# A change to a kernel

A Trainium2 kernel in raw Bass. Each change is traced through the code before it is run; then its result is given, and at the end why.

## The inputs

From the reference program:

~~~python
kernel_name = 'mk_adj_preln_d2_adj_128_7e5ce6'
_drawn_inputs = setup_inputs
def setup_inputs(seed: int = 0):
    np.random.seed(seed)
    _w = jnp.asarray
    def _rec_inputs():
        import jax
        import jax.numpy as jnp
        _gk = jax.random.key(seed)
        x = -0.000929 + 1 * jax.random.normal(jax.random.fold_in(_gk, 1), (3327, 128), jnp.float32)
        _w = (1.0 + jnp.arange(3327, dtype=jnp.float32)) ** -0.5
        _w = _w / _w.mean()
        _pij = jnp.clip(0.00120228 * _w[:, None] * _w[None, :], 0.0, 1.0)
        _a = jax.random.uniform(jax.random.fold_in(_gk, 2), (3327, 3327)) < _pij
        _a = jnp.logical_or(_a, jnp.eye(3327, dtype=bool))
        _af = _a.astype(jnp.float32)
        _af = _af * jax.random.uniform(jax.random.fold_in(_gk, 3), (3327, 3327), jnp.float32, 0.05, 1)
        adj = _af
        return x, adj
    x, adj = _rec_inputs()
    def _L0_gnn_setup():
        import jax, jax.numpy as jnp
        import numpy as np
        N = 8192
        F = 128
        key = jax.random.key(seed)
        k1, k2, k3 = jax.random.split(key, 3)
        x = jax.random.normal(k1, (N, F), dtype=jnp.float32)
        adj = jax.random.uniform(k2, (N, N), dtype=jnp.float32)
        limit = float(np.sqrt(6.0 / (F + F)))
        weight = jax.random.uniform(k3, (F, F), dtype=jnp.float32, minval=-limit, maxval=limit)
        return {'x': x, 'adj': adj, 'weight': weight}
    _L0_gnn_all = _L0_gnn_setup()
    _L0_gnn_in = {k: v for k, v in _L0_gnn_all.items() if k in ('weight', )}
    del _L0_gnn_all
    def _L1_gnn_setup():
        import jax, jax.numpy as jnp
        import numpy as np
        N = 1024
        D = 128
        H = 8
        key = jax.random.key(seed)
        ks = jax.random.split(key, 7)
        s = (D * H) ** (-0.5)
        return {'x': jax.random.normal(ks[0], (N, D), dtype=jnp.float32), 'spatial_encoding': jax.random.normal(ks[1], (N, N), dtype=jnp.float32), 'edge_encoding': jax.random.normal(ks[2], (N, N), dtype=jnp.float32), 'Wq': jax.random.normal(ks[3], (D * H, D), dtype=jnp.float32) * s, 'Wk': jax.random.normal(ks[4], (D * H, D), dtype=jnp.float32) * s, 'Wv': jax.random.normal(ks[5], (D * H, D), dtype=jnp.float32) * s, 'Wo': jax.random.normal(ks[6], (D, D * H), dtype=jnp.float32) * s}
    _L1_gnn_all = _L1_gnn_setup()
    _L1_gnn_in = {k: v for k, v in _L1_gnn_all.items() if k in ('Wq', 'Wk', 'Wv', 'Wo', )}
    del _L1_gnn_all
    return {
        "x": x,
        "adj": adj,
        "L0_gnn_weight": _L0_gnn_in["weight"],
        "L1_gnn_Wq": _L1_gnn_in["Wq"],
        "L1_gnn_Wk": _L1_gnn_in["Wk"],
        "L1_gnn_Wv": _L1_gnn_in["Wv"],
        "L1_gnn_Wo": _L1_gnn_in["Wo"],
    }
def setup_inputs(seed=0):
    import zlib
    import numpy as np
    out = dict(_drawn_inputs(seed))
    spreads = {}
    factors = {'L1_gnn_Wq': 8.0, 'L1_gnn_Wk': 8.0, 'L1_gnn_Wv': 6.345, 'L1_gnn_Wo': 8.0}
    for name, (base, spread) in spreads.items():
        noise = np.random.default_rng([zlib.crc32(name.encode()), seed]).standard_normal(out[name].shape)
        drawn = base * np.exp(spread * noise) if base else spread * noise
        out[name] = jnp.asarray(drawn.astype(out[name].dtype))
    for name, factor in factors.items():
        out[name] = (out[name] * factor).astype(out[name].dtype)
    return out
~~~

## The kernel

This version passes the check below. Parts that the changes do not touch are left out, as marked.

~~~python
import concourse.bass as bass
from concourse import mybir
from contextlib import ExitStack
def graph_layers_kernel(nc, x, adj, w0, wq, wk, wv, wo, out):
    fp32 = mybir.dt.float32
    fp16 = mybir.dt.float16
    ACT = mybir.ActivationFunctionType
    ALU = mybir.AluOpType
    AX = mybir.AxisListType
    N, F = x.shape
    P = 128
    NT = (N + P - 1) // P
    NP = NT * P
    LAST = N - (NT - 1) * P
    H = wq.shape[0] // F
    HEADS = F
    GH = 8
    NG = HEADS // GH
    WB = 476
    NBL = (NP + WB - 1) // WB
    XC = 416
    XB = 64
    XG = 13
    LEAD = 264
# ... lines 25 to 31 left out
    CYCLE = len(ORDER)
    TURN = sum(step.count("x") for step in ORDER)
    HELD = 14
    FIRST = 24
    LATER = (1, 0, 1)
# ... lines 37 to 43 stand in the diff
    MAX_STEP = 64.0
    FAR = -1.0e30
    LOW = -3.0e38
    EPS = 1e-5
    def dram(name, shape, dt):
# ... lines 49 to 55 stand in the diff
    oh_t = dram("out_planes", (H + 1, GP), fp32)
    adj_last, adjT, v_rows = last_t.ap(), adjT_t.ap(), v_t.ap()
    x1_t = dram("x_after_0", (NP, F), fp32)
    x1_rows = x1_t.ap().rearrange("(t p) f -> p t f", p=P)
# ... lines 60 to 66 stand in the diff
    v_heads = bass.AP(v_t, 0, [[H, NP], [N * H, HEADS], [1, H]]).rearrange("(t p) d h -> p t d h", p=P)
# ... lines 68 to 74 stand in the diff
        wait(pool, ready, 1)
        pool.affine_select(out=tile, in_=tile, compare_op=ALU.not_equal, fill=1.0, base=0,
                           pattern=[[-1, n]], channel_multiplier=1).then_inc(done, 1)
    top = ExitStack()
    def wait(eng, sem, value):
        eng.wait_ge(sem, value)
    with top:
# ... lines 82 to 85 left out
        with ExitStack() as shared:
            sb, pb, sem = open_(shared)
            mq = [sb(f"mq{i}", [P, GH, 2 * P], fp16) for i in range(3)]
            mk = [sb(f"mk{i}", [P, GH, XC], fp16) for i in range(3)]
# ... lines 90 to 93 left out
            m_pln = [sb(f"m_pln{i}", [P, 2, 4, GH], fp16) for i in range(2)]
            m_tr = sb("m_tr", [P, 2, 32], fp16)
# ... lines 96 to 102 left out
            s_pc = sem("s_pc")
            s_mp = sem("s_mp")
            s_mr = sem("s_mr")
# ... lines 106 to 109 left out
            STEPS = NG * NBL * NT * 4
            JOBS = NG * NBL * NT
            UNITS = NG * XG * XB
            def first_key(c):
                return min(c * 2 * XC, N - 2 * XC)
            def max_bias(sp, x, gi):
                c, t = gi // 2, gi % 2
                rows, cols = slice(x * 256 + t * P, x * 256 + (t + 1) * P), slice(first_key(c), first_key(c) + 2 * XC)
                src = adj_last[:, cols] if 2 * x + t == NT - 1 else adj[rows, cols]
                sp.dma_start(adj_row[gi % 4][:], src).then_inc(s_ar[gi % 4], 16)
            def max_queries(sp, g, x, buf):
                cols = slice(x * 256, (x + 1) * 256)
                for rg in range(2):
                    base = 64 * rg
                    sp.dma_start(mq[buf][base:base + 8, :, :], q_heads[0:8, ds(g * GH, GH), cols]).then_inc(s_mq[buf], 16)
                    sp.dma_start(mq[buf][base + 8:base + 24, :, :], q_heads[0:16, ds(g * GH, GH), cols]).then_inc(s_mq[buf], 16)
            def max_keys(sp, g, c, buf):
                for rg in range(2):
                    base = 64 * rg
                    cols = slice(first_key(c) + rg * XC, first_key(c) + (rg + 1) * XC)
                    sp.dma_start(mk[buf][base:base + 16, :, :], k_heads[0:16, ds(g * GH, GH), cols]).then_inc(s_mk[buf], 16)
                    sp.dma_start(mk[buf][base + 16:base + 24, :, :], k_heads[0:8, ds(g * GH, GH), cols]).then_inc(s_mk[buf], 16)
# ... lines 132 to 135 left out
            def max_loads(sp, u):
# ... lines 137 to 144 left out
                if u % 64 == 10:
# ... lines 146 to 151 left out
                    if 0 <= x < UNITS // 64:
                        wait(sp, s_tr, x + 1)
                        if x % XG == 0 and x // XG >= 3:
                            wait(sp, s_mx, 64 * NBL * (x // XG - 2))
                        store_maxima(sp, x // XG % 3, x % XG)
            def max_planes(pool, xh, p):
                wait(pool, s_mr, xh + 1)
                nc.gpsimd.tensor_scalar(m_neg[:], m_full[p][:], -1.0 / MAX_STEP, None, ALU.mult).then_inc(s_pc, 1)
                nc.gpsimd.tensor_scalar(m_pln[p][:, :, 0, :], m_full[p][:].rearrange("p (t d) -> p t d", t=2), -1.0 / MAX_STEP, None, ALU.mult).then_inc(s_pc, 1)
                wait(pool, s_pc, xh * 3 + 2)
                nc.gpsimd.tensor_tensor(m_pln[p][:, :, 1, :], m_neg[:].rearrange("p (t d) -> p t d", t=2), m_pln[p][:, :, 0, :], ALU.subtract).then_inc(s_pc, 1)
                wait(pool, s_pc, xh * 3 + 3)
                nc.gpsimd.tensor_scalar(m_pln[p][:, :, 2:4, :], m_pln[p][:, :, 0:2, :], -1.0, None, ALU.mult).then_inc(s_mp, 1)
                wait(pool, s_mp, xh + 1)
            def max_reduce(dve, xh):
                dve.wait_ge(s_t, xh * 64 + 64)
                nc.vector.tensor_reduce(m_full[xh % 2][:], m_part[xh % 2][:].rearrange("p c a -> p a c"), AX.X, ALU.max).then_inc(s_mr, 1)
            def max_turn(dve, xh):
                dve.wait_ge(s_mp, xh + 1)
                dve.wait_ge(s_st, xh * 64 + 64)
                nc.vector.transpose(m_tr[:].rearrange("p a b -> p (a b)"), m_pln[xh % 2][:].rearrange("p t a d -> p (t a d)")).then_inc(s_tr, 1)
            def sweep(dve, v):
                xh, u = v // 64, v % 64
                gi, d = u // 8, u % 8
                c, t = gi // 2, gi % 2
                if d == 0:
                    dve.wait_ge(s_ar[gi % 4], xh * 32 + 16 * (gi // 4 + 1))
                dve.wait_ge(s_x[u % 2], xh * 32 + (u // 2 + 1))
                x_ = X[u % 2][:, :, 0:XC]
                nc.vector.tensor_tensor_reduce(out=swept[u % 2][:], in0=x_, in1=adj_row[gi % 4][:].rearrange("p (a b) -> p a b", a=2),
                                               scale=1.0, scalar=LOW, op0=ALU.add, op1=ALU.max,
                                               accum_out=m_part[xh % 2][:, c, GH * t + d:GH * t + d + 1]).then_inc(s_t, 1)
                if u == 1 and xh:
                    max_reduce(dve, xh - 1)
                if u == 6 and xh:
                    max_turn(dve, xh - 1)
            def maximum(pe, u, rg):
# ... lines 189 to 192 left out
                if rg == 1:
# ... lines 194 to 199 left out
                base = 64 * rg
                done = nc.tensor.matmul(X[u % 2][:, rg, 0:XC], mq[x % 3][base:base + XR, d, t * P:(t + 1) * P], mk[c % 3][base:base + XR, d, :], start=True, stop=True)
                if rg == 0:
                    done.then_inc(s_x[u % 2], 1)
            with ExitStack() as c1:
                sb, pb, sem = open_(c1)
                row = [sb(f"row{i}", [P, NP], fp32) for i in range(RB)]
                aT = [sb(f"aT{i}", [P, NT, P], fp32) for i in range(2)]
                xs = sb("xs", [P, NT, F], fp32)
                hn = sb("hn", [P, NT, F], fp32)
                wT = sb("wT", [F, 3, H * P], fp32)
# ... lines 211 to 217 stand in the diff
                upd_s = sb("upd_s", [P, F], fp32)
                h2 = sb("h2", [P, F], fp32)
                hT = [sb(f"hT{i}", [F, P], fp32) for i in range(2)]
                stats = sb("stats", [P, NT, 6], fp32)
                mv = sb("mv", [P, NT, 2], fp32)
                rstd = sb("rstd", [P, NT], fp32)
# ... lines 224 to 230 stand in the diff
                scales = sb("scales", [P, 2], fp32)
                wst = aT[1][:, 0:3 * H, :].rearrange("p (i h) f -> p i h f", h=H)
                w_sq = v_out[0]
                tr = [pb(f"tr{i}", [P, 512], fp32) for i in range(2)]
                pj = pb("pj", [P, 512], fp32)
                acc = pb("acc", [P, 512], fp32)
                agg, upd, hTp, wsum = acc[:, 0:P], pj[:, 0:P], pj[:, P:2 * P], pj[:, 2 * P:2 * P + 2]
# ... lines 238 to 241 left out
                s_cst = sem("s_cst")
# ... lines 243 to 266 left out
                s_rs2 = sem("s_rs2")
                s_h2 = sem("s_h2")
                s_ht = sem("s_ht")
# ... lines 270 to 278 stand in the diff
                s_ok = [sem(f"s_ok{i}") for i in range(2)]
                s_ov = [sem(f"s_ov{i}") for i in range(2)]
                s_xo = sem("s_xo")
                GROUPS = [(4 * i, min(4, NT - 4 * i)) for i in range((NT + 3) // 4)]
                GN = len(GROUPS)
# ... lines 284 to 292 left out
                def units_at(t, g):
                    if t < XT or t >= XT + EU // sum(UT):
                        return []
                    u = sum(UT) * (t - XT) + sum(UT[:g])
                    return range(u, u + UT[g])
                with nc.Block() as block:
                    @block.sync
                    def _(sp):
# ... lines 301 to 311 left out
                        for i in range(NT):
# ... lines 313 to 317 left out
                            if i == RB - 1:
                                sp.dma_start(w0s[:], w0[:, :]).then_inc(s_in, 16)
                                for j, rows in enumerate((wq.rearrange("(b h) f -> b h f", h=H), wk.rearrange("(b h) f -> b h f", h=H),
                                                          wv.rearrange("(j p) f -> p j f", p=P))):
                                    sp.dma_start(wst[:, j, :, :], rows).then_inc(s_w, 16)
                        for t in range(NT + 2):
                            if 1 <= t and t - 1 + RB < NT:
                                n = GN * t - 1
# ... lines 326 to 328 left out
                            if 1 <= t <= NT:
                                n = GN * t - 1
                                wait(sp, s_ev[n % 2], n // 2 + 1)
                                wait(sp, s_ev[1 - n % 2], (n - 1) // 2 + 1)
                                sp.dma_start(adjT_cols[:, :, (t - 1) * P:t * P], aT[(t - 1) % 2][:]).then_inc(s_at[(t - 1) % 2], 16)
# ... lines 334 to 348 stand in the diff
                                sp.dma_start(x1_rows[:, 0:NT - 1, :], xs[:, 0:NT - 1, :]).then_inc(s_xo, 16)
                            if t == NT + 1:
                                wait(sp, s_res, 2 * NT)
                                sp.dma_start(x1_rows[:, NT - 1:NT, :], xs[:, NT - 1:NT, :]).then_inc(s_xo, 16)
                            if t == XT - 1:
                                for s in range(2):
                                    wait(sp, s_oq[s], 16)
# ... lines 356 to 362 left out
                            for g in range(GN):
                                for u in units_at(t, g):
                                    max_loads(sp, u)
                        wait(sp, s_xo, 48)
                        for s in range(2):
                            wait(sp, s_at[s], 16 * (NT // 2))
                            wait(sp, s_oq[s], 16 * (NT // 2))
                            wait(sp, s_ok[s], 16 * (NT // 2))
                            wait(sp, s_ov[s], 16 * (NT // 2))
                    @block.gpsimd
                    def _(pool):
                        pool.memset(row[slot(NT - 1)][96:P, :], 0.0).then_inc(s_rp, 1)
                        wait(pool, s_rp, 1)
# ... lines 376 to 388 stand in the diff
                            pool.memset(mq[b][:], 0.0).then_inc(s_cst, 1)
                        wait(pool, s_lnv, 1)
                        nc.gpsimd.tensor_tensor(rstd[:], rstd[:], expo[:], ALU.pow).then_inc(s_rstd, 1)
                        wait(pool, s_wb, 2)
                        nc.gpsimd.tensor_tensor(base[:], base[:], power[:], ALU.pow).then_inc(s_wp, 1)
                        wait(pool, s_wp, 1)
                        nc.gpsimd.tensor_tensor(scales[:], base[:].rearrange("p (a b) -> p b a", a=2)[:, 0, :], base[:].rearrange("p (a b) -> p b a", a=2)[:, 1, :], ALU.mult).then_inc(s_wp, 1)
                        wait(pool, s_wp, 2)
                        nc.gpsimd.tensor_scalar(scales[:, 0:1], scales[:, 0:1], HALF_SCALE, None, ALU.mult).then_inc(s_wp, 1)
                        wait(pool, s_deg, NT + 1)
                        nc.gpsimd.tensor_tensor(dis[:], deg[:], expo[:], ALU.pow).then_inc(s_d, 1)
                        for t in range(1, NT + 1):
                            e = t - 1
# ... lines 402 to 418 stand in the diff
                    @block.scalar
                    def _(act):
                        for i in range(NT):
                            t = NT - 1 - i
                            s = slot(t)
                            for w in (0, 1):
                                if i == 8 + 2 * w:
                                    act.wait_ge(s_wp, 3)
                                    act.wait_ge(s_wt, w + 1)
                                    nc.scalar.activation(wT[:, w, :].rearrange("p (a b) -> p a b", a=2), X[w][:], ACT.Copy, scale=scales[:, w:w + 1]).then_inc(s_wc, 1)
                            if i == 12:
                                act.wait_ge(s_wt, 3)
                                nc.scalar.activation(wT[:, 2, :].rearrange("p (a b) -> p a b", a=2), X[0][:], ACT.Copy).then_inc(s_wc, 1)
# ... lines 432 to 434 left out
                        def project(t, i, h):
                            e, s, cols = t - 1, (t - 1) % 2, slice(512 * h, 512 * h + 512)
                            act.wait_ge(s_pj, 6 * e + 2 * i + h + 1)
# ... lines 438 to 448 stand in the diff
                                nc.scalar.activation(v_out[s][:, cols], pj[:], ACT.Copy).then_inc(s_vc, 1)
                        act.wait_ge(s_id, 1)
                        for t in range(NT + 1):
                            for g in range(GN):
                                if t < NT:
                                    n = GN * t + g
                                    if n % 2 == 0:
                                        g0, m = GROUPS[g]
                                        act.wait_ge(s_trp[0], n // 2 + 1)
                                        if g < 2 and t >= 2:
                                            act.wait_ge(s_at[t % 2], 16 * (t // 2))
                                            act.wait_ge(s_ag, GN * (t - 1))
                                        nc.scalar.activation(aT[t % 2][:, g0:g0 + m, :], tr[0][:, 0:m * P].rearrange("p (a b) -> p a b", b=P), ACT.Copy).then_inc(s_ev[0], 1)
                                if t >= 1 and g == 0:
                                    act.wait_ge(s_ag, GN * t)
                                    if t >= 3:
                                        act.wait_ge(s_u, t - 2)
                                    nc.scalar.activation(aggs[(t - 1) % 2][:], agg, ACT.Copy).then_inc(s_agc, 1)
# ... lines 467 to 469 left out
                    @block.vector
                    def _(dve):
# ... lines 472 to 483 left out
                        for i in range(2):
                            flat = wst[:, i, :, :].rearrange("p h f -> p (h f)")
                            link(nc.vector.tensor_tensor(w_sq[:], flat, flat, ALU.mult))
# ... lines 487 to 490 left out
                        for i in range(2):
                            nc.vector.tensor_scalar(base[:, 2 * i:2 * i + 2], wsum, 1e-30, None, ALU.add).then_inc(s_wb, 1)
# ... lines 493 to 502 left out
                        link(nc.vector.tensor_tensor(hn[:], xs[:], mv[:, :, 0:1].to_broadcast((P, NT, F)), ALU.subtract))
                        degree(NT - 8)
                        dve.wait_ge(s_rstd, 1)
                        link(nc.vector.tensor_tensor(hn[:], hn[:], rstd[:].unsqueeze(2).to_broadcast((P, NT, F)), ALU.mult))
# ... lines 507 to 513 left out
                        nc.vector.tensor_tensor(hn[:], hn[:], dis[:].unsqueeze(2).to_broadcast((P, NT, F)), ALU.mult).then_inc(s_h, 1)
                        def row_update(e):
                            dve.wait_ge(s_u, e + 1)
                            nc.vector.tensor_scalar(upd_s[:], upd, dis[:, e:e + 1], 0.0, ALU.mult, ALU.max).then_inc(s_res, 1)
# ... lines 518 to 523 left out
                        def row_norm(e):
# ... lines 525 to 527 left out
                            nc.vector.tensor_scalar(h2[:], xs[:, e, :], mv[:, e, 0:1], rstd[:, e:e + 1], ALU.subtract, ALU.mult).then_inc(s_h2, 1)
                        def row_turn(e):
                            dve.wait_ge(s_ht, e + 1)
                            if e >= 2:
                                dve.wait_ge(s_pj, 6 * (e - 1))
                            nc.vector.tensor_scalar(hT[e % 2][:], hTp, 0.0, None, ALU.max).then_inc(s_htc, 1)
# ... lines 534 to 540 stand in the diff
                                dve.wait_ge((s_oq, s_ok)[i][s], 16 * (e // 2))
                            part = (q_parts, k_parts)[i][s]
                            nc.vector.tensor_tensor(part[:, 1, cols], pj[:], part[:, 0, cols], ALU.subtract).then_inc(s_lo, 1)
                        for t in range(NT + 1):
                            for g in range(GN):
                                if t < NT:
                                    n = GN * t + g
                                    if n % 2 == 1:
                                        g0, m = GROUPS[g]
                                        dve.wait_ge(s_trp[1], n // 2 + 1)
                                        if g < 2 and t >= 2:
                                            dve.wait_ge(s_at[t % 2], 16 * (t // 2))
                                            dve.wait_ge(s_ag, GN * (t - 1))
# ... lines 554 to 566 left out
                                for u in units_at(t, g):
                                    sweep(dve, u)
                    @block.tensor
                    def _(pe):
                        pe.wait_ge(s_id, 1)
                        pe.wait_ge(s_w, 48)
                        for i in range(3):
                            if i == 2:
                                pe.wait_ge(s_wc, 1)
                            for h in range(H):
                                last = nc.tensor.transpose(X[i % 2][:, h // 4, (h % 4) * P:(h % 4 + 1) * P], wst[:, i, h, :], ident[:])
# ... lines 578 to 584 stand in the diff
                        pe.wait_ge(s_in, 48)
                        pe.wait_ge(s_h, 1)
                        def products(t, g):
                            g0, m = GROUPS[g]
                            n = GN * t + g
# ... lines 590 to 595 left out
                                last = nc.tensor.matmul(agg, hn[:, b, :], aT[t % 2][:, b, :], start=False, stop=(b == NT - 1))
                            last.then_inc(s_ag, 1)
                        def project(t, i, h):
                            e = t - 1
# ... lines 600 to 606 stand in the diff
                            else:
                                pe.wait_ge(s_lo, 4 * e + 2 * i + h)
                            nc.tensor.matmul(pj[:], hT[e % 2][:], wT[:, i, h * 512:(h + 1) * 512], start=True, stop=True).then_inc(s_pj, 1)
                        for t in range(NT + 1):
                            for g in range(GN):
                                if t < NT:
                                    n = GN * t + g
# ... lines 614 to 623 left out
                                for u in units_at(t, g):
                                    maximum(pe, u, 1)
                                    maximum(pe, u, 0)
                                if g == 0 and t >= 1:
                                    products(t - 1, GN - 1)
# ... lines 629 to 640 left out
            with ExitStack() as c4:
                sb, pb, sem = open_(c4)
                k_res = sb("k_res", [P, GH // 2, NP], fp16)
                q_blk = [sb(f"q_blk{i}", [P, GH // 2, WB], fp16) for i in range(2)]
# ... lines 645 to 650 left out
                s_set = sem("s_set")
# ... lines 652 to 657 left out
                s_ak = [sem(f"s_ak{i}") for i in range(AK)]
                s_pv = sem("s_pv")
                s_oc = sem("s_oc")
                s_os = [sem(f"s_os{i}") for i in range(2)]
# ... lines 662 to 667 stand in the diff
                def job_of(f):
                    i = f // 3 - OFF[f % 3]
                    return (3 * (i // 8) + f % 3, i % 8) if i >= 0 else (-1, 0)
                in_block = [sorted(((fill_of(NT * n + s, 4 * q + 3), s, q) for s in range(NT) for q in range(2))) for n in range(3)]
                at_rank = [[(s, q) for _, s, q in rows] for rows in in_block]
                rank_at = [{sq: r for r, sq in enumerate(rows)} for rows in at_rank]
# ... lines 674 to 696 left out
                def width(n):
                    return min(WB, NP - n % NBL * WB)
                AFTER = HELD + 2
                LATE = FIRST + 4
                CYCLES = -(-(STEPS + AFTER) // CYCLE)
# ... lines 702 to 704 left out
                step_of = {u: p for p in range(-LEAD, CYCLES * CYCLE + AFTER) for u in range(unit_at(p), unit_at(p + 1))}
                def maxima_needed(n):
                    return XG * (n // NBL) + -(-min((n % NBL + 1) * WB, NP) // (2 * P))
                def group_values(eng, g, piece, heads=range(GH)):
                    r0, r1 = PIECES[piece]
                    for h in heads:
                        eng.dma_start(v_pad[:, r0:r1, h, 16 * (h // 4):16 * (h // 4) + H],
                                      v_heads[:, r0:r1, ds(g * GH + h, 1), :].rearrange("p t d h -> p (t d) h")).then_inc(s_v[piece], 16)
                with nc.Block() as block:
                    @block.sync
                    def _(sp):
                        def group_keys(g, piece):
                            r0, r1 = PIECES[piece]
                            cols = slice(r0 * P, r1 * P)
# ... lines 719 to 728 stand in the diff
                            for rg in range(2):
                                base = 64 * rg
# ... lines 731 to 745 stand in the diff
                        def store_out(g, bl, par):
                            n = min(WB, N - bl * WB)
                            for d in range(GH):
                                row = 32 * (d % 4) + 16 * (d // 4)
                                sp.dma_start(o_heads[:, ds(g * GH + d, 1), bl * WB:bl * WB + n].rearrange("r d m -> r (d m)"), o_sb[par][row:row + H + 1, 0:n]).then_inc(s_os[par], 16)
                        def tick(p):
# ... lines 752 to 756 left out
                            if p >= 4 and p % 4 == 0 and p // 4 + AK - 1 < JOBS:
                                j = p // 4 + AK - 1
                                wait(sp, s_b[(j - AK) % 3], (j - AK) // 3 + 1)
                                keys_bias(j % NT, j // NT % NBL, j % AK)
                            for n in range(max(p // 104, 1), p // 104 + 4):
                                if n >= NG * NBL:
                                    continue
                                if p == 104 * (n - 1) + 12:
                                    if n >= 2:
                                        fills_done(NT * (n - 1) - 1)
                                    queries(n // NBL, n % NBL, n % 2)
                                if p == max(step_of[64 * maxima_needed(n) + 15], 104 * (n - 1) + 13):
# ... lines 769 to 772 left out
                                    load_maxima(n // NBL % 3, n % NBL, n % 2)
                            for g in (p // (104 * NBL), p // (104 * NBL) + 1):
                                if g < 1 or g >= NG:
                                    continue
                                for piece, (r0, r1) in enumerate(PIECES):
                                    j = NT * (NBL * g - 1) + r1 - 1
                                    if p == 4 * j + 15:
                                        fills_done(j)
                                        group_keys(g, piece)
                                    if p == AFTER + 2 * rank_of(j, 1) + 5:
                                        wait(sp, s_pv, 2 * rank_of(j, 1) + 2)
                                        group_values(sp, g, piece)
                            if (p - AFTER) % 104 == 2 and p > AFTER + 2:
                                n = (p - AFTER) // 104 - 1
                                wait(sp, s_oc, n + 1)
# ... lines 788 to 794 stand in the diff
                        for piece in range(len(PIECES)):
                            for rg in range(2):
                                wait(sp, s_kz[rg], piece + 1)
                            group_keys(0, piece)
# ... lines 799 to 807 left out
                        for par in range(2):
                            wait(sp, s_os[par], 64 * NG * NBL)
                    @block.gpsimd
                    def _(pool):
                        pool.memset(v_pad[:], 0.0).then_inc(s_vz, 1)
                        wait(pool, s_vz, 1)
                        pool.memset(v_pad[:, :, 0:4, 8:9], 1.0).then_inc(s_vz, 1)
                        pool.memset(v_pad[:, :, 4:8, 24:25], 1.0).then_inc(s_vz, 1)
                        wait(pool, s_vz, 3)
# ... lines 817 to 824 stand in the diff
                            w = width(j // NT)
                            if j >= 3:
                                act.wait_ge(s_e[j % 3], 8 * (j // 3))
                            act.wait_ge(s_ak[j % AK], 16 * (j // AK + 1))
                            nc.scalar.activation(S[j % 3][:, 0:w], adj_key[j % AK][:, 0:w], ACT.Copy).then_inc(s_b[j % 3], 1)
                        def exponential(f):
# ... lines 831 to 833 left out
                            b, w = j % 3, width(j // NT)
                            act.wait_ge(s_s[b], 8 * (j // 3) + d + 1)
                            nc.scalar.activation(prob[born(j, d // 4) % QR][:, d % 4, 0:w], S[b][:, 0:w], ACT.Exp, scale=2.0).then_inc(s_e[b], 1)
                        zero = mk[0][32:64, 0, 0:1].to_broadcast((32, GH // 2))
                        for r0, r1 in PIECES:
                            nc.scalar.activation(k_res[32:64, :, r0 * P:r1 * P], zero.unsqueeze(2).to_broadcast((32, GH // 2, (r1 - r0) * P)), ACT.Copy, bias=MAX_STEP).then_inc(s_kz[0], 1)
# ... lines 840 to 842 left out
                        def turn(f):
                            for late in range(2):
                                j, d = job_of(f - late)
                                if d == GH - 1 and LATER[j % 3] == late and j + 3 < JOBS:
                                    bias(j + 3)
                        copied = {place(104 * (n + 1) - 1): n for n in range(NG * NBL)}
                        for f in range(2 * CYCLE * CYCLES + 1):
                            if f in copied:
# ... lines 851 to 854 left out
                                nc.scalar.activation(o_sb[n % 2][:, 0:width(n)], O[:, 0:width(n)], ACT.Copy).then_inc(s_oc, 1)
                            exponential(f)
                            turn(f)
                    @block.vector
# ... lines 859 to 865 stand in the diff
                        max_turn(dve, NG * XG - 1)
                    @block.tensor
                    def _(pe):
                        pe.wait_ge(s_set, 2)
                        for b in range(3):
                            nc.tensor.matmul(S[b][:, 0:WB], q_blk[1][0:64, 0, 0:P], q_blk[1][0:64, 1, :], start=True, stop=True).then_inc(s_z, 1)
                        def scores(f):
                            j, d = job_of(f)
                            if j < 0 or j >= JOBS:
                                return
                            b, n, s = j % 3, j // NT, j % NT
# ... lines 877 to 883 stand in the diff
                                        if s == r0:
                                            pe.wait_ge(s_kr[piece], 128 * (n // NBL + 1))
                                pe.wait_ge(s_b[b], j // 3 + 1)
                            else:
                                pe.wait_ge(s_e[b], 8 * (j // 3) + d)
                            base = 64 * (d % 2)
                            nc.tensor.matmul(S[b][:, 0:w], k_res[base:base + KR, d // 2, s * P:(s + 1) * P], q_blk[n % 2][base:base + KR, d // 2, 0:w],
                                             start=False, stop=True, skip_group_check=True).then_inc(s_s[b], 1)
                        def values(half, wide):
# ... lines 893 to 897 left out
                            w = width(n)
                            first = rank % (2 * NT) == 0 and h == 0
                            if first and n:
                                pe.wait_ge(s_oc, n)
                            if h == 0:
                                if n % NBL == 0 and q == 0:
                                    for piece, (r0, r1) in enumerate(PIECES):
                                        if s == r0:
                                            pe.wait_ge(s_v[piece], 128 * (n // NBL + 1))
                                pe.wait_ge(s_e[j % 3], 8 * (j // 3) + 4 * q + 4)
                            cols = slice(0, w) if wide == 2 else slice(w // 2 * h, w // 2 * (h + 1))
                            for d in range(4):
                                done = nc.tensor.matmul(O[32 * d:32 * d + 32, cols], v_pad[:, s, 4 * q + d, :], prob[born(j, q) % QR][:, d, cols],
                                                        start=first, stop=True, skip_group_check=True)
# ... lines 912 to 928 left out
        with ExitStack() as c5:
            sb, pb, sem = open_(c5)
            ident = sb("ident3", [P, P], fp32)
            wo_s = sb("wo_s", [F, P, H], fp32)
            wo_T = sb("wo_T", [P, H, F], fp32)
            x1s = sb("x1s", [P, NT, F], fp32)
            res = sb("res", [P, NT, F], fp32)
            oh_in = [sb(f"oh_in{i}", [P, H + 1, P], fp32) for i in range(NT)]
            rec = [sb(f"rec{i}", [P, P], fp32) for i in range(2)]
            oh_T = [sb(f"oh_T{i}", [P, H, P], fp32) for i in range(2)]
# ... lines 939 to 941 left out
            s_set = sem("s_eset")
# ... lines 943 to 955 left out
            with nc.Block() as block:
                @block.sync
                def _(sp):
                    for t in range(NT):
                        sp.dma_start(oh_in[t][:], oh_rows[t * P:(t + 1) * P, :, :]).then_inc(s_in[t], 16)
# ... lines 961 to 968 left out
                @block.gpsimd
                def _(pool):
                    identity(pool, ident[:], P, s_set, s_set)
                @block.scalar
                def _(act):
                    act.dma_start(wo_s[:], wo.rearrange("f (b h) -> f b h", h=H)).then_inc(s_w, 16)
                    for j in range(2):
                        act.wait_ge(s_wt, j + 1)
                        nc.scalar.activation(wo_T[:, 4 * j:4 * j + 4, :], wt[j][:].rearrange("p (a b) -> p a b", a=4), ACT.Copy).then_inc(s_wc, 1)
                    for t in range(NT):
                        for j in range(2):
# ... lines 980 to 982 left out
                            nc.scalar.activation(oh_T[t % 2][:, 4 * j:4 * j + 4, :], tr[t % 2][j][:].rearrange("p (a b) -> p a b", a=4), ACT.Copy).then_inc(s_tc, 1)
                @block.vector
                def _(dve):
                    for t in range(NT + 2):
                        if t < NT:
# ... lines 988 to 990 left out
                            nc.vector.reciprocal(rec[t % 2][:], oh_in[t][:, H, :]).then_inc(s_re, 1)
                            dve.wait_ge(s_re, t + 1)
                            nc.vector.tensor_tensor(oh_in[t][:, 0:H, :], oh_in[t][:, 0:H, :], rec[t % 2][:].unsqueeze(1).to_broadcast((P, H, P)), ALU.mult).then_inc(s_no, 1)
# ... lines 994 to 999 left out
                @block.tensor
                def _(pe):
                    pe.wait_ge(s_set, 2)
                    pe.wait_ge(s_w, 16)
                    for h in range(H):
# ... lines 1005 to 1007 left out
                    for t in range(NT + 1):
                        if t < NT:
                            pe.wait_ge(s_no, t + 1)
                            for h in range(H):
# ... lines 1012 to 1016 left out
                        if t >= 1:
# ... lines 1018 to 1022 left out
                            for h in range(H):
                                if h % 4 == 0:
                                    pe.wait_ge(s_tc, 2 * e + h // 4 + 1)
                                last = nc.tensor.matmul(pr[e % 2][:, 0:F], oh_T[e % 2][:, h, :], wo_T[:, h, :], start=(h == 0), stop=(h == H - 1))
# ... lines 1027 to 1044 left out
~~~

## The check

Each version is built for the chip and then run in the instruction-level simulator with its race detector on. The run must end, and the outputs must be finite and agree with the reference within bounds. A version can fail by a data race, a semaphore race, a deadlock, NaN or inf, wrong values, a read of memory that it has not written, or a refusal by the build. The simulator fills memory that was never written with NaN and refuses most reads of bytes that still belong to an earlier tile. The race detector takes semaphore waits and drains, with what follows from them, as order. Queue order serves between TensorE's matmuls and transposes, except in the row-tile case below; on another engine it does not order a compute instruction's write after an earlier compute instruction's read, whatever the distance. It also counts as data races, when nothing orders them, two engines on one PSUM bank and 32-partition quadrant, reads included; two matmuls from different row tiles of one tiling mode into one bank and quadrant; and two Pool instructions in which different Q7 cores both read or both write the same 16 partitions, the cores being counted from each operand's start partition. A wait on an engine's compute instruction covers its earlier compute instructions. Most reads of SBUF or PSUM bytes last written under another tensor's name are refused, padding included.

## Change 1, to the kernel above

~~~diff
--- before.py
+++ after.py
@@ -37,7 +37,7 @@
     AK = 12
     QR = 8
     PIECES = ((0, 9), (9, 18), (18, 26))
-    KR = 52
+    KR = 60
     XR = 40
     GP = NP * P
     HALF_SCALE = float(F) ** -0.5 / 2
@@ -49,7 +49,7 @@
         return nc.dram_tensor(name, shape, dt)
     last_t = dram("adj_last", (P, NP), fp32)
     adjT_t = dram("adj_by_key", (NP, NP), fp32)
-    q_t = dram("q_planes", (4 * H, GP), fp16)
+    q_t = dram("q_planes", (2 * H, GP), fp16)
     k_t = dram("k_planes", (2 * H, GP), fp16)
     v_t = dram("v_rows", (NP, H * P), fp32)
     m_t = dram("maxima", (3, 4, GH, NP), fp16)
@@ -60,7 +60,7 @@
     adjT_cols = adjT.rearrange("(t p) n -> p t n", p=P)
     def by_head(t, rows):
         return bass.AP(t, 0, [[GP, rows], [N, HEADS], [1, NP]])
-    q_heads, k_heads = by_head(q_t, 4 * H), by_head(k_t, 2 * H)
+    q_heads, k_heads = by_head(q_t, 2 * H), by_head(k_t, 2 * H)
     k_pairs = k_heads.rearrange("r (a b) m -> r a b m", b=2)
     q_pairs = q_heads.rearrange("r (a b) m -> r a b m", b=2)
     m_pairs = m_t.ap().rearrange("g r (a b) m -> g r a b m", b=2)
@@ -68,7 +68,7 @@
     o_heads = bass.AP(oh_t, 0, [[GP, H + 1], [N, HEADS], [1, N]])
     def by_row(t, rows):
         return t.ap().rearrange("r (i b) -> i r b", b=P)
-    q_rows, k_rows, oh_rows = by_row(q_t, 4 * H), by_row(k_t, 2 * H), by_row(oh_t, H + 1)
+    q_rows, k_rows, oh_rows = by_row(q_t, 2 * H), by_row(k_t, 2 * H), by_row(oh_t, H + 1)
     ds = bass.ds
     def identity(pool, tile, n, ready, done):
         pool.memset(tile, 0.0).then_inc(ready, 1)
@@ -211,7 +211,7 @@
                 ident = sb("ident", [P, P], fp32)
                 ones = sb("ones", [P, P], fp32)
                 w0s = sb("w0s", [F, F], fp32)
-                q_parts = [sb(f"q_parts{i}", [P, 4, H * P], fp16) for i in range(2)]
+                q_parts = [sb(f"q_parts{i}", [P, 2, H * P], fp16) for i in range(2)]
                 k_parts = [sb(f"k_parts{i}", [P, 2, H * P], fp16) for i in range(2)]
                 v_out = [sb(f"v_out{i}", [P, H * P], fp32) for i in range(2)]
                 aggs = [sb(f"aggs{i}", [F, P], fp32) for i in range(2)]
@@ -224,7 +224,6 @@
                 expo = sb("expo", [P, NT], fp32)
                 deg = sb("deg", [P, NT], fp32)
                 dis = sb("dis", [P, NT], fp32)
-                minus = sb("minus", [P, 2], fp16)
                 w_sum = sb("w_sum", [P, 2], fp32)
                 power = sb("power", [P, 4], fp32)
                 base = sb("base", [P, 4], fp32)
@@ -270,9 +269,8 @@
                 s_htc = sem("s_htc")
                 s_pj = sem("s_pj")
                 s_hi = sem("s_hi")
-                s_ng = sem("s_ng")
+                s_qh = sem("s_qh")
                 s_lo = sem("s_lo")
-                s_nl = sem("s_nl")
                 s_vc = sem("s_vc")
                 s_at = [sem(f"s_at{i}") for i in range(2)]
                 s_oq = [sem(f"s_oq{i}") for i in range(2)]
@@ -334,15 +332,14 @@
                             if t >= 2:
                                 e = t - 2
                                 s, r = e % 2, slice(e * P, (e + 1) * P)
-                                wait(sp, s_ng, 2 * e + 2)
+                                wait(sp, s_qh, 2 * e + 2)
                                 wait(sp, s_lo, 4 * e + 4)
-                                wait(sp, s_nl, 2 * e + 2)
                                 sp.dma_start(q_rows[r, :, :], q_parts[s][:].rearrange("p s (h b) -> p (s h) b", b=P)).then_inc(s_oq[s], 16)
                                 sp.dma_start(k_rows[r, :, :], k_parts[s][:].rearrange("p s (h b) -> p (s h) b", b=P)).then_inc(s_ok[s], 16)
                                 wait(sp, s_vc, 2 * e + 2)
                                 sp.dma_start(v_rows[r, :], v_out[s][:]).then_inc(s_ov[s], 16)
                             if t == 2:
-                                wait(sp, s_cst, 12)
+                                wait(sp, s_cst, 11)
                                 sp.dma_start(oh_t.ap()[:, N * P:GP], ones[0:H + 1, :]).then_inc(s_xo, 16)
                             if t == NT:
                                 wait(sp, s_res, 2 * NT - 2)
@@ -376,13 +373,12 @@
                         for s in range(RB):
                             pool.memset(row[s][:, N:NP], FAR).then_inc(s_pad, 1)
                         pool.memset(expo[:], -0.5).then_inc(s_cst, 1)
-                        pool.memset(minus[:], -1.0).then_inc(s_cst, 1)
                         pool.memset(ones[:], 1.0).then_inc(s_cst, 1)
                         pool.memset(power[:], 0.25).then_inc(s_cst, 1)
-                        wait(pool, s_cst, 4)
+                        wait(pool, s_cst, 3)
                         pool.memset(power[:, 0:1], -0.25).then_inc(s_cst, 1)
                         pool.memset(power[:, 3:4], -0.25).then_inc(s_cst, 1)
-                        wait(pool, s_cst, 6)
+                        wait(pool, s_cst, 5)
                         identity(pool, ident[:], P, s_zero, s_id)
                         for b in range(3):
                             pool.memset(mk[b][:], 0.0).then_inc(s_cst, 1)
@@ -402,17 +398,7 @@
                             s = e % 2
                             wait(pool, s_var, e + 1)
                             nc.gpsimd.tensor_tensor(rstd[:, e:e + 1], rstd[:, e:e + 1], expo[:, 0:1], ALU.pow).then_inc(s_rs2, 1)
-                            for g in range(4):
-                                for u in units_at(t, g):
-                                    if u % 64 == 1 and u > 64:
-                                        max_planes(pool, u // 64 - 1, (u // 64 - 1) % 2)
-                            if e >= 2:
-                                wait(pool, s_oq[s], 16 * (e // 2))
-                            for h in range(2):
-                                cols = slice(512 * h, 512 * h + 512)
-                                wait(pool, s_lo, 4 * e + h + 1)
-                                nc.gpsimd.tensor_tensor(q_parts[s][:, 3, cols], q_parts[s][:, 1, cols], minus[:, 0:1].to_broadcast((P, 512)), ALU.mult).then_inc(s_nl, 1)
-                            for g in range(4, GN):
+                            for g in range(GN):
                                 for u in units_at(t, g):
                                     if u % 64 == 1 and u > 64:
                                         max_planes(pool, u // 64 - 1, (u // 64 - 1) % 2)
@@ -438,11 +424,7 @@
                             if i < 2:
                                 if h == 0 and e >= 2:
                                     act.wait_ge((s_oq, s_ok)[i][s], 16 * (e // 2))
-                                first = nc.scalar.activation((q_parts, k_parts)[i][s][:, 0, cols], pj[:], ACT.Copy)
-                                if i == 1:
-                                    first.then_inc(s_hi, 1)
-                                else:
-                                    nc.scalar.activation(q_parts[s][:, 2, cols], pj[:], ACT.Copy, scale=-1.0).then_inc(s_ng, 1)
+                                nc.scalar.activation((q_parts, k_parts)[i][s][:, 0, cols], pj[:], ACT.Copy).then_inc((s_qh, s_hi)[i], 1)
                             else:
                                 if h == 0 and e >= 2:
                                     act.wait_ge(s_ov[s], 16 * (e // 2))
@@ -534,7 +516,7 @@
                         def rest(e, i, h):
                             s, cols = e % 2, slice(512 * h, 512 * h + 512)
                             if i == 0:
-                                dve.wait_ge(s_ng, 2 * e + h + 1)
+                                dve.wait_ge(s_qh, 2 * e + h + 1)
                             else:
                                 dve.wait_ge(s_hi, 2 * e + h + 1)
                             if e >= 2 and h == 0:
@@ -578,7 +560,7 @@
                             last.then_inc(s_wt, 1)
                             if i == 1:
                                 pe.wait_ge(s_ws, 2)
-                                pe.wait_ge(s_cst, 6)
+                                pe.wait_ge(s_cst, 5)
                                 nc.tensor.matmul(wsum, ones[:], w_sum[:], start=True, stop=True).then_inc(s_wm, 1)
                         pe.wait_ge(s_wc, 3)
                         pe.wait_ge(s_wb, 2)
@@ -600,7 +582,7 @@
                             if i == 0 and h == 0:
                                 pe.wait_ge(s_htc, e + 1)
                             elif i == 0 or (i == 1 and h == 0):
-                                pe.wait_ge(s_ng, 2 * e + 2 * i + h)
+                                pe.wait_ge(s_qh, 2 * e + 2 * i + h)
                                 pe.wait_ge(s_lo, 4 * e + 2 * i + h)
                             elif h == 1 and i == 2:
                                 pe.wait_ge(s_vc, 2 * e + 1)
@@ -662,6 +644,7 @@
                 s_kr = [sem(f"s_kr{i}") for i in range(len(PIECES))]
                 s_v = [sem(f"s_v{i}") for i in range(len(PIECES))]
                 s_qp = [sem(f"s_qp{i}") for i in range(2)]
+                s_qn = sem("s_qn")
                 def fill_of(j, d):
                     b = j % 3
                     return 8 * (j - b) + 3 * (OFF[b] + d) + b
@@ -719,10 +702,10 @@
                             for rg in range(2):
                                 base = 64 * rg
                                 sp.dma_start(k_res[base:base + 16, :, cols], k_pairs[0:16, ds(g * 4, 4), rg, cols]).then_inc(s_kr[piece], 16)
-                                sp.dma_start(k_res[base + 16:base + 24, :, cols], k_pairs[0:8, ds(g * 4, 4), rg, cols]).then_inc(s_kr[piece], 16)
+                                sp.dma_start(k_res[base + 16:base + 32, :, cols], k_pairs[0:16, ds(g * 4, 4), rg, cols]).then_inc(s_kr[piece], 16)
                                 n = 3 + rg
-                                sp.dma_start(k_res[base + 24:base + 40, 4 - n:4, cols], k_pairs[0:16, ds(g * 4, n), 1 - rg, cols]).then_inc(s_kr[piece], 16)
-                                sp.dma_start(k_res[base + 40:base + 48, 4 - n:4, cols], k_pairs[0:8, ds(g * 4, n), 1 - rg, cols]).then_inc(s_kr[piece], 16)
+                                sp.dma_start(k_res[base + 32:base + 48, 4 - n:4, cols], k_pairs[0:16, ds(g * 4, n), 1 - rg, cols]).then_inc(s_kr[piece], 16)
+                                sp.dma_start(k_res[base + 48:base + 56, 4 - n:4, cols], k_pairs[0:8, ds(g * 4, n), 1 - rg, cols]).then_inc(s_kr[piece], 16)
                         def queries(g, bl, par):
                             w = width(bl)
                             cols = slice(bl * WB, bl * WB + w)
@@ -731,15 +714,15 @@
                                 sp.dma_start(q_blk[par][base:base + 8, :, 0:w], q_pairs[0:8, ds(g * 4, 4), rg, cols]).then_inc(s_qp[par], 16)
                                 sp.dma_start(q_blk[par][base + 8:base + 24, :, 0:w], q_pairs[0:16, ds(g * 4, 4), rg, cols]).then_inc(s_qp[par], 16)
                                 n = 3 + rg
-                                sp.dma_start(q_blk[par][base + 24:base + 32, 4 - n:4, 0:w], q_pairs[16:24, ds(g * 4, n), 1 - rg, cols]).then_inc(s_qp[par], 16)
-                                sp.dma_start(q_blk[par][base + 32:base + 48, 4 - n:4, 0:w], q_pairs[16:32, ds(g * 4, n), 1 - rg, cols]).then_inc(s_qp[par], 16)
+                                sp.dma_start(q_blk[par][base + 32:base + 40, 4 - n:4, 0:w], q_pairs[0:8, ds(g * 4, n), 1 - rg, cols]).then_inc(s_qp[par], 16)
+                                sp.dma_start(q_blk[par][base + 40:base + 56, 4 - n:4, 0:w], q_pairs[0:16, ds(g * 4, n), 1 - rg, cols]).then_inc(s_qp[par], 16)
                         def keys_bias(s, bl, buf):
                             sp.dma_start(adj_key[buf][:, 0:width(bl)], adjT[s * P:(s + 1) * P, bl * WB:bl * WB + width(bl)]).then_inc(s_ak[buf], 16)
                         def load_maxima(third, bl, par):
                             w = width(bl)
                             cols = slice(bl * WB, bl * WB + w)
                             for rg in range(2):
-                                base = 64 * rg + 48
+                                base = 64 * rg + 56
                                 n = 3 + rg
                                 sp.dma_start(q_blk[par][base:base + 2, :, 0:w], m_pairs[third, 0:2, :, rg, cols]).then_inc(s_mx, 16)
                                 sp.dma_start(q_blk[par][base + 2:base + 4, 4 - n:4, 0:w], m_pairs[third, 2:4, 0:n, 1 - rg, cols]).then_inc(s_mx, 16)
@@ -788,7 +771,7 @@
                                 store_out(n // NBL, n % NBL, n % 2)
                         for j in range(AK):
                             keys_bias(j, 0, j)
-                        wait(sp, s_set, 3)
+                        wait(sp, s_set, 2)
                         queries(0, 0, 0)
                         wait(sp, s_st, 64 * maxima_needed(0) + 64)
                         load_maxima(0, 0, 0)
@@ -817,8 +800,22 @@
                         for piece, (r0, r1) in enumerate(PIECES):
                             pool.memset(k_res[96:P, :, r0 * P:r1 * P], MAX_STEP).then_inc(s_kz[1], 1)
                             wait(pool, s_kz[1], piece + 1)
+                        def negate(n):
+                            w = width(n)
+                            wait(pool, s_qp[n % 2], 128 * (n // 2 + 1))
+                            for rg in range(2):
+                                rows = q_blk[n % 2][64 * rg + 32:64 * rg + 56, :, 0:w]
+                                nc.gpsimd.tensor_scalar(rows, rows, -1.0, None, ALU.mult).then_inc(s_qn, 1)
+                                wait(pool, s_qn, 2 * n + rg + 1)
+                        negate(0)
+                        block = 1
                         for xh in range((EU - 2) // 64, NG * XG):
                             max_planes(pool, xh, xh % 2)
+                            while block < NG * NBL and step_of[64 * xh + 74] > 104 * (block - 1) + 12:
+                                if block > 1 and step_of[64 * xh + 10] > 104 * (block - 1) + 12:
+                                    raise ValueError("a block's queries are turned late")
+                                negate(block)
+                                block += 1
                     @block.scalar
                     def _(act):
                         def bias(j):
@@ -859,7 +856,6 @@
                     def _(dve):
                         for b in range(2):
                             nc.vector.memset(q_blk[b][:], 0.0).then_inc(s_set, 1)
-                        nc.vector.memset(k_res[0:32, 0:1, :], 0.0).then_inc(s_set, 1)
                         for v in range(EU, NG * XG * XB):
                             sweep(dve, v)
                         max_reduce(dve, NG * XG - 1)
@@ -877,7 +873,7 @@
                             w = width(n)
                             if d == 0:
                                 if s == 0:
-                                    pe.wait_ge(s_qp[n % 2], 128 * (n // 2 + 1))
+                                    pe.wait_ge(s_qn, 2 * (n + 1))
                                     pe.wait_ge(s_mx, 64 * (n + 1))
                                 if n % NBL == 0:
                                     for piece, (r0, r1) in enumerate(PIECES):
~~~

### Trace

1. Hunks in order.
- `KR` 52 to 60: contraction rows of the `scores` matmul, `k_res` and `q_blk` partitions 0:60 and 64:124.
- `q_t`, `q_heads`, `q_rows`, `q_parts`: 4 planes to 2 (16 rows in DRAM).
- `minus` removed; `s_ng` renamed `s_qh`; `s_nl` removed; `s_cst` counts lowered by one (12 to 11, 4 to 3, 6 to 5).
- Pool loop in c1: negation of plane 1 removed, with its waits on `s_oq` and `s_lo`; the two `max_planes` loops merged.
- ScalarE `project`: one Copy, incrementing `s_qh` or `s_hi`; `rest` and the TensorE `project` wait on `s_qh`.
- New `s_qn`; `group_keys`, `queries`, `load_maxima` get new partition offsets.
- `s_set` wait 3 to 2; the memset of `k_res[0:32, 0:1, :]` removed.
- New Pool `negate(n)` on `q_blk` partitions 32:56 and 96:120; `scores` waits `s_qn` instead of `s_qp`.

2. `s_cst`: expo 1, ones 2, power 3, two patches 5, three `mk` and three `mq` memsets 11. The new waits 3, 5 and 11 land on those points.

3. `s_qh`: one increment per (e, h) for i = 0, as `s_ng` had. Waits `2*e+h+1`, `2*e+2` and `2*e+2*i+h` give 1, 2 and 1 or 2 at e = 0, and 52 at e = 25 for the store. The removed Pool block wrote only plane 3, so `s_nl` and its `s_oq` wait guarded nothing else. Planes 0 and 1 are stored after `s_qh` and `s_lo`; `max_queries` reads rows 0:16 only, within the new shape.

4. Row pairing, per base. Before: k was hi, lo, hi at 0:24 against q hi, hi, lo; k other-head hi, lo, hi at 24:48 against negated q; maxima at 48:52 against 64.0. After: k 0:16 hi, lo; 16:32 hi, lo; q 0:8 hi, 8:24 hi, lo; q 24:32 is never loaded. Is it zero? `nc.vector.memset(q_blk[b][:], 0.0)` writes it and nothing touches it later, so the extra k lo rows add 0. Rows 32:56 pair k hi, lo, hi with q hi, hi, lo, negated in place, which is exact in fp16. Maxima sit at 56:60 and 120:124, outside the negated rows. The sums match the old ones.

5. Who writes `k_res` under its name before the first read? Partitions 0:32 and 64:96 are now fully loaded for all four slots. Partitions 32:64 get `MAX_STEP` from the ScalarE Copy, 96:128 from the Pool memset, both before `group_keys(0, piece)` through `s_kz`. For rg = 0, n = 3, slot 0 of rows 32:56 keeps 64.0; the matching q rows of slot 0 stay zero (negated, −0.0), so the product is 0. The removed memset covered old rows 24:32 of slot 0, now loaded. `s_set` gets two increments and is waited at 2 by both engines.

6. DMA counts are unchanged: 8 per `group_keys` and per `queries` (128), 4 per `load_maxima` (64). `negate` waits `128*(n//2+1)`: 128, 128, 256 for n = 0, 1, 2, the values `scores` used before.

7. Legality of `negate`: an SBUF fp16 operand on Pool, 24 partitions from 32 or 96, both quadrant starts, input and output identical. The two instructions are separated by `wait(pool, s_qn, 2*n+rg+1)`: 1, 2, then 3, 4. Before it stand the `k_res` memset with its `s_kz[1]` wait or `max_planes` ending in `wait(pool, s_mp, xh + 1)`; after it, `max_planes` follows the `s_qn` wait. The Trainium skill, GPSIMD Engine Reference, warns that consecutive Pool instructions are no barrier between Q7 cores; here every neighbour is behind a completion wait.

8. Ordering of `negate(n)` on `q_blk`. The DMA writes are covered by `s_qp`; the memset through `s_set` and the queries. Scores of block n−2 read the buffer, but `fills_done(NT*(n-1)-1)` precedes `queries(n)`. The next load, `queries(n+2)`, follows scores of block n, which waited `s_qn >= 2*(n+1)`. `load_maxima` writes partitions 56:60 and 120:124, disjoint bytes. The warm-up matmul reads `q_blk[1][0:64]` after `s_set`; `queries(1)` has no `fills_done`. Is `negate(1)` ordered after it? It waits on the `queries(1)` DMAs, issued at p = 12; whether SP's earlier waits reach `s_z` lies in lines left out. By p = 8 SP has waited on `s_b`, and the passing queries wrote that same partition range at that point, so whatever orders them also orders `negate(1)`, which follows them.

9. Does the ValueError fire? NBL = ceil(3328/476) = 7, 112 blocks, block period 104 steps, XG = 13 units of 64 per group of 728 steps, so one xh spans about 56 steps at steady pace. `negate(block)` is placed at the first xh with `step_of[64*xh+74] > T`, T = 104*(block−1)+12. At the previous xh the test failed, so `step_of[64*(xh-1)+74] = step_of[64*xh+10] <= T`, unless block was still lower then and was held back. The while loop drains every eligible block, so holding back happens only at the first xh. There p starts at `EU - LEAD` = −24; block 1 is exempt. For block 2 to raise, the first `step_of[64*xh+10]` would exceed 116. `unit_at` is left out, but units from `EU` start at p = −24, so this is not reached.

10. Are the `step_of` keys all present? The last xh is 207, key 64*207+74 = 13322, above UNITS = 13312. The test short-circuits on `block < NG * NBL`. Block 111 has T = 11452. The maxima lead by up to 264 steps and the last unit is needed for block 111's `load_maxima`, near p = 11453 or later: `step_of[64*maxima_needed(n)+15]` with n = 111 is key 64*208+15 = 13327, already used by the passing code. So keys to 13327 exist.

11. Is every block negated? Block 111 needs some xh <= 207 with `step_of[64*xh+74] > 11452`, at best key 13322. If the maxima stream ends earlier than step 11452, late blocks are never negated and `scores` waits on `s_qn` for ever. Pace: after the 264 lead steps, whose first `EU` units run in c1, the units run at TURN per CYCLE (left out). 13312 units over 11648 steps is 1.143 per step; the head start lets the pace be lower or lets the stream finish early. Maxima are kept for three groups (`% 3`), and `max_loads` waits `s_mx >= 64*NBL*(g-2)`, so a lead of up to two groups is allowed. With `max(step_of[...+15], 104*(n-1)+13)` both cases are provided for. The deciding lines are left out.

12. Deadlock through Pool order? `negate(block)` follows `max_planes(xh)` and waits for queries issued at p = T, with `step_of[64*xh+10] <= T`. SP before T needs `s_tr` for xh at most, at unit 64*(xh+1)+10, whose step exceeds T; so it needs only `max_planes` up to xh−1 or xh, all before the negate. `negate(0)` needs `queries(0)`, behind `s_set` only. Scores of the block come about 92 steps later. No cycle.

13. Weighing. Counts, pairing and initial values close. The riskiest new access is the in-place Pool negation, closed by `wait(pool, s_qp[n % 2], ...)` and `pe.wait_ge(s_qn, 2 * (n + 1))`. The open point is step 11, which no printed line turns into a fault. The forecast is a pass, with a deadlock on the last blocks as the main alternative.

Verdict before the run: it passes the check (chance of passing: 62 in 100).

### Result

The version passed the check. It also gave the right result on a Trainium2 chip.

## Why change 1 passed

A near version failed with a data race:

~~~text
RaceCondition: Serialization hazard (Pool instruction with Q7 core 0 reading SBUF partitions 32-47 then Pool instruction with Q7 core 2 reading SBUF partitions 32-47): the earlier instruction is Pool instruction #72 and engine Pool is only synchronized with Pool instructions through #71 when the current instruction issues; two Q7 cores both reading, or both writing, the same 16 SBUF partitions at the same time can corrupt data and hang the Pool engine (seen on trn2 hardware). Make the Pool engine wait for the earlier instruction's completion before it issues the current one.
Earlier instruction:
[cut]
~~~

From that version to this one:

~~~diff
--- before.py
+++ after.py
@@ -804,7 +804,8 @@
                             w = width(n)
                             wait(pool, s_qp[n % 2], 128 * (n // 2 + 1))
-                            for base in (32, 96):
-                                rows = q_blk[n % 2][base:base + 24, :, 0:w]
+                            for rg in range(2):
+                                rows = q_blk[n % 2][64 * rg + 32:64 * rg + 56, :, 0:w]
                                 nc.gpsimd.tensor_scalar(rows, rows, -1.0, None, ALU.mult).then_inc(s_qn, 1)
+                                wait(pool, s_qn, 2 * n + rg + 1)
                         negate(0)
                         block = 1
~~~

The riskiest new code is `negate`, two in-place Pool `tensor_scalar` instructions on `q_blk`, at partitions 32:56 and 96:120. The near version issued them with no wait between or after them and failed with the hazard the message states: two Q7 cores both reading, or both writing, the same 16 partitions, while Pool was synchronized only through #71. The rule comes from the check and the message, with cores counted from the operand's start partition.

The message puts the earlier instruction, #72, on core 0 at partitions 32-47, which fits the `rg = 0` negation starting at partition 32. The later one reads 32-47 on core 2, so its operand starts at partition 0. That cannot be the negation at 96. Besides `negate`, Pool runs only `max_planes` from there on in this block, and the next instruction it issues is the first `tensor_scalar` on `m_full[p][:]`, whose `wait(pool, s_mr, xh + 1)` does not cover the negation.

The added `wait(pool, s_qn, 2 * n + rg + 1)` gives 1, 2 for n = 0 and 3, 4 for n = 1, so both negations are complete before the next Pool instruction issues. The values hold because `nc.vector.memset(q_blk[b][:], 0.0)` leaves rows 24:32 zero against the extra key rows, and `pe.wait_ge(s_qn, 2 * (n + 1))` holds `scores` until the signs are turned.

The trace in hindsight. Step 7 decided it: "after it, `max_planes` follows the `s_qn` wait", though it cited the read-after-write warning rather than the two-core rule of the message. Step 12 is loose, though not false, in "`s_tr` for xh at most, at unit 64*(xh+1)+10, whose step exceeds T": the negate sits at the first xh with `step_of[64*xh+74] > T`, so SP before T needs `s_tr` only through xh−1; the conclusion stands. Steps 8, 9 and 11 rested on left-out lines (`s_z`, `unit_at`, the pace). The pass settles them: no ValueError, all 112 blocks negated, and no race with the warm-up matmul.

To carry over. When a Pool compute instruction is added on an operand that starts at partition 32 or 96, check that a wait that covers its completion, or an explicit drain, stands before the next Pool instruction that also reads, or also writes, the same partitions from another start, even on a different tensor.
